# A change to a kernel

A Trainium2 kernel in raw Bass. Each change is traced through the code before it is run; then its result is given, and at the end why.

## The inputs

From the reference program:

~~~python
kernel_name = 'mk_adaln_attn_ffn_d1_seqx_r8_0d0b8c'
~~~

The reference program's inputs, by name, type and shape:

~~~text
x: float32 [64, 32, 512]
itok_B_0_15: int32 [64]
condB_codebook: float32 [64]
L0_cond_weights: float32 [16, 32, 32]
L0_attn_Wq: float32 [512, 4096]
L0_attn_bq: float32 [4096]
L0_attn_Wk: float32 [512, 4096]
L0_attn_bk: float32 [4096]
L0_attn_Wv: float32 [512, 4096]
L0_attn_bv: float32 [4096]
L0_attn_Wo: float32 [4096, 512]
L0_attn_bo: float32 [512]
L0_attn_gq: float32 [4096]
L0_attn_gk: float32 [4096]
L0_cond2_weight: float32 [512, 512]
L0_cond2_scale_log: float32 [512, 4, 1]
L0_cond2_lora_A: float32 [64, 512]
L0_cond2_lora_B: float32 [512, 64]
L0_ffn_A: float32 [8, 16, 512]
L0_ffn_B: float32 [8, 512, 16]
L0_ffn_Wr: float32 [8, 512]
L0_ffn_br: float32 [8]
~~~

## The kernel

This version passes the check below. Parts that the changes do not touch are left out, as marked.

~~~python
from contextlib import ExitStack
import concourse.bass as bass
from concourse import mybir
F32 = mybir.dt.float32
F32R = mybir.dt.float32r
I32 = mybir.dt.int32
ALU = mybir.AluOpType
ACT = mybir.ActivationFunctionType
AX = mybir.AxisListType.X
P = 128
B, C, D = 64, 32, 512
KI = D // P
TOK = B * C
HALF = TOK // 2
NT = TOK // P
NB = P // C
NCH = 4
TC = NT // NCH
CH = TC * P
H = 32
DH = 128
INNER = H * DH
S16 = 16
NP = H // 2
EPS = 1e-6
SCORE_SCALE = 1.0 / DH ** 0.5
G = 4
RANK = 64
LORA_SCALE = 32.0 / RANK
NCODE = 64
E_ = 8
R_ = 16
LR = E_ * R_ + E_
OUT_SCALE = E_ * (32.0 / R_)
BIG = 3.0e38
MAGIC = 12582912.0
LOG2E = 1.4426950408889634
LN2_HI, LN2_LO = 0.693359375, -2.12194440e-4
TAYLOR = [1 / 5040, 1 / 720, 1 / 120, 1 / 24, 1 / 6, 1 / 2, 1.0]
N_QK = 2 * H
N_V = 32
N_ST = N_QK + N_V
QUADS = 8
STEPS = NCH * NP
NG = STEPS // 4
WA = {1: 0, 2: 256, 6: 1024, 5: 1280, 7: 2048, 3: 2560}
WA_LO = {1: 512, 2: 512, 6: 512, 5: 512, 7: 256, 3: 256, 4: 256}
WV = {1: 0, 2: 3072, 5: 1536, 6: 2560, 7: 4096, 4: 5120, 3: 6144}
WV_LO = {1: 512, 2: 1024, 5: 2048, 6: 3584, 7: 4608, 4: 5632, 3: 6656}
def wa_cols(j, h):
    return (3072 + 512 * (h % 2)) if j == 4 else WA[j]
def levels_qk(s):
    return 0 if s < 5 or s > 58 else 2 if s % 6 == 2 else 1
def levels_v(s):
    u = s - N_QK
    if u < 5 or u >= 28:
        return {3: 1, 4: 2, 28: 1}.get(u, 0)
    if u >= 23:
        return 2 if u == 27 else 3
    return (3, 2, 3, 2)[u % 4]
def build(nc, x_nat, x_tr, cond_w, cond_idx, codebook, wqk, wv_in, wo_in, vecs, bo, w2, scale_log,
          lora_a, lora_bt, awr, bmat, br, out_t):
    spill = nc.dram_tensor("score_spill", (H, P, NT * C), F32, kind="Internal").ap()
    v_spill = nc.dram_tensor("v_spill", (NP, NT, P, 2 * DH), F32, kind="Internal").ap()
    with ExitStack() as ctx:
        def sb(name, shape, dt=F32):
            return ctx.enter_context(nc.sbuf_tensor(name, shape, dt))
        def sem(name):
            return ctx.enter_context(nc.semaphore(name))
        vec = sb("vec", [P, H, 5])
# ... lines 71 to 81 left out
        ek = sb("ek", [P, KI * G])
        er = sb("er", [P, KI * G])
        ep = sb("ep", [P, KI * G])
        e2i = sb("e2i", [P, KI * G], I32)
        gscale = sb("gscale", [P, KI * G])
        grec = sb("grec", [P, KI * G])
# ... lines 88 to 96 left out
        snap = sb("snap", [P, 4, 512])
        qreg = sb("qreg", [P, 4096])
        accr = sb("accr", [P, 4096])
        sqst = sb("sqst", [P, 5, 512])
        with ExitStack() as mem_a:
            xs_hi = mem_a.enter_context(nc.sbuf_tensor("xs_hi", [P, 7, 2, HALF], F32R))
            xs_lo = mem_a.enter_context(nc.sbuf_tensor("xs_lo", [P, 7, 2, HALF], F32R))
            with ExitStack() as mem_qk:
                wa = mem_qk.enter_context(nc.sbuf_tensor("wa", [P, 4096], F32R))
                qk = mem_qk.enter_context(nc.sbuf_tensor("qk", [P, 4096], F32))
            with ExitStack() as mem_v:
                wv = mem_v.enter_context(nc.sbuf_tensor("wv", [P, 7168], F32R))
                vo = mem_v.enter_context(nc.sbuf_tensor("vo", [P, 2, 512], F32))
        with ExitStack() as mem_b:
            wo_main = mem_b.enter_context(nc.sbuf_tensor("wo_main", [P, 14, 2, 1024], F32R))
            ot = mem_b.enter_context(nc.sbuf_tensor("ot", [P, 2, 2, 2, CH], F32R))
            wo_tail = mem_b.enter_context(nc.sbuf_tensor("wo_tail", [P, 2, 2, 1024], F32R))
        mixw = qreg[:, 0:2048].rearrange("p (t n) -> p t n", t=NT)
        cw = qreg[0:S16, 2048:3072]
        idx_f = qreg[0:S16, 3072:3136]
        onehot = qreg[0:S16, 3136:3200]
        row_f = qreg[0:S16, 3200:3201]
        x_in = {c: t[:, k * 2048:(k + 1) * 2048].rearrange("p (t f) -> p t f", t=TC)
                for c, t, k in ((0, qk, 0), (2, qk, 1), (1, accr, 0), (3, accr, 1))}
        b12 = (sqst[:, 0, :], snap[:, 2, :])
        tt = ({j: sqst[:, j, :] for j in (1, 2, 3, 4)},
              {j: qreg[:, 1536 + j * 512:2048 + j * 512] for j in (1, 2, 3, 4)})
        blk = {(name, par): qk[:, (2 * i + par) * 512:(2 * i + par + 1) * 512]
               for i, name in enumerate(("q_lo", "q_hi", "k_lo", "k_hi")) for par in range(2)}
        blk["q_lo", 2] = sqst[:, 3, :]
        acc = accr[:, :].rearrange("p (a n) -> p a n", a=2)
# ... lines 128 to 157 left out
        def wo_slot(p):
            return wo_main[:, p] if p < 14 else wo_tail[:, p - 14]
        bank = [ctx.enter_context(nc.psum_tensor(f"bank{i}", [P, 512], F32)) for i in range(8)]
        def bank_a(s):
            return bank[4 - 4 * (s % 2)]
        def bank_b(s):
            return bank[5 - 4 * (s % 2)]
        def bank_c(s):
            return bank[6 - 4 * (s % 2)]
        def values(b):
            return vb_first if b in (1, 3) else vb[b % 2]
        def pv_bank(b, r):
            return bank[4 + 2 * (b % 2) + r]
        def pv_part(b, r, h):
            return pv_bank(b, r)[:, h * 256:(h + 1) * 256].rearrange("p (t n) -> p t n", t=TC)
        def ot_part(o, r):
            return o.rearrange("p (t r n) -> p r t n", t=TC, r=2)[:, r]
        def mix_bank(g, r):
            return bank[4 * (g == 1) + r]
        def mix_block(q, j):
            src = bank[0][q * C:(q + 1) * C, :].rearrange("p (m t j) -> p j t m", m=C // NB, j=NB)[:, j]
            return mixw[j * C:(j + 1) * C, :, j * C + q:(j + 1) * C:NB], src
        ld_cond = sem("ld_cond")
        ld_x = [sem(f"ld_x{c}") for c in range(NCH)]
        ld_vec = sem("ld_vec")
        ld_code = sem("ld_code")
        ld_quant = [sem("ld_quant0"), sem("ld_quant1")]
        ld_awr = sem("ld_awr")
        ld_ffn = sem("ld_ffn")
        ld_raw = sem("ld_raw")
# ... lines 188 to 197 left out
        mix_done = sem("mix_done")
        onehot_done = sem("onehot_done")
        vec_ready = sem("vec_ready")
        chain = sem("chain")
        mixed = sem("mixed")
        x_act = sem("x_act")
        x_dve = sem("x_dve")
# ... lines 205 to 262 left out
        def sq_q_lo(s):
            return 4 * s + 1
        def sq_k_hi(s):
            return 4 * s + 2
        def sq_k_lo(s):
            return 4 * s + 3
        def sq_q_hi(s):
            return 4 * s + 4
        SQ_DIRECT = 8
        N_SQ = 4 * N_QK
        def sq_slot(count):
            return sqst[:, (count - 1 - SQ_DIRECT) % 3, :]
        def acc_of(kind, n):
            return acc[:, kind, n * CH:(n + 1) * CH]
        def quad(s):
            return (s - N_QK) // 4
        block = ctx.enter_context(nc.Block())
        @block.sync
        def _(sp):
            def load_x(c):
                sp.dma_start(x_in[c], x_nat[:, c * TC:(c + 1) * TC, :]).then_inc(ld_x[c], 16)
            sp.dma_start(cw, cond_w).then_inc(ld_cond, 16)
            load_x(0)
            load_x(2)
            sp.dma_start(wraw[:, 0:1024], wqk[0]).then_inc(ld_raw, 16)
            load_x(1)
            load_x(3)
            sp.dma_start(br_sb[:, :], br).then_inc(ld_ffn, 16)
            sp.dma_start(bo_sb[:, :], bo).then_inc(ld_ffn, 16)
            def load_raw(h):
                sp.wait_ge(w_lo[1], h)
                sp.wait_ge(w_lo[4], h)
                sp.wait_ge(s_added[3], h)
                sp.wait_ge(s_added[4], h)
                sp.dma_start(wraw[:, 0:1024], wqk[h]).then_inc(ld_raw, 16)
# ... lines 298 to 333 left out
            def store_v(s, c, done):
                u = s - N_QK
                pair, t0 = 2 * (u // 4) + (c // 10 - 1), 8 * (c % 10 - 1) + 2 * (u % 4)
                sp.wait_ge(done, s + 1)
                sp.dma_start(v_spill[pair, t0:t0 + 2].rearrange("t p n -> p t n"),
                             v_out[c].rearrange("p (t n) -> p t n", t=2)).then_inc(v_stored[c], 16)
            def load_scores(q):
                c, g = q // 4, q % 4
                if q >= 2:
                    sp.wait_ge(pt_ready, 4 * (q - 1))
                sp.dma_start(sc[q % 2].rearrange("p (a n) -> p a n", a=8),
                             spill[8 * g:8 * g + 8, :, c * TC * C:(c + 1) * TC * C].rearrange("a p n -> p a n"))\
                  .then_inc(ld_sc[q % 2], 16)
            def load_v(b):
                if b >= 2:
                    sp.wait_ge(pv_done, b - 1)
                c, p = b // NP, b % NP
                sp.dma_start(values(b), v_spill[p, c * TC:(c + 1) * TC].rearrange("t p n -> p t n"))\
                  .then_inc(ld_v[b % 2], 16)
            def load_wo(p):
                if p >= 2:
                    sp.wait_ge(wo_lo, p - 1)
                sp.dma_start(wo_raw[p % 2], wo_in[p]).then_inc(ld_wo[p % 2], 16)
# ... lines 357 to 403 left out
            def load_res(c):
                if c == 0:
                    sp.wait_ge(low_raw, 2)
                elif c == 1:
                    sp.wait_ge(wo_lo, NP)
                else:
                    sp.wait_ge(stored, 16 * KI * (c - 1))
                sp.dma_start(xr[c % 2], x_tr[:, :, c * CH:(c + 1) * CH]).then_inc(ld_res[c % 2], 16)
            def store_out(c, i):
                sp.wait_ge(fin_done, c * KI + i + 1)
                sp.dma_start(out_t[:, i, c * CH:(c + 1) * CH], xr[c % 2][:, i, :]).then_inc(stored, 16)
# ... lines 415 to 438 left out
            for i in range(KI):
                store_out(NCH - 1, i)
            sp.wait_ge(stored, 16 * NCH * KI)
        @block.tensor
        def _(pe):
            def warm_up(count):
                for _ in range(count):
                    pe.matmul(bank[7][:, 0:P], rqk[:, 0:P], rqk[:, 0:P], start=True, stop=True)
            pe.wait_ge(warm_ready, 1)
            warm_up(6)
            pe.wait_ge(ld_cond, 32)
            pe.wait_ge(onehot_done, 1)
            for m in range(C // NB):
                ins = pe.matmul(bank[0][:, m * B:(m + 1) * B], cw[:, m * P:(m + 1) * P], onehot, start=True, stop=True)
            ins.then_inc(mix_raw, 1)
            warm_up(13)
            def mix(g):
                n, kt = g // 2, g % 2
                for r, (c, i) in enumerate(((n, kt), (n + 2, kt), (n + 2, kt + 2), (n, kt + 2))):
                    pe.wait_ge(ld_x[c], 16)
                    if g >= 2:
                        pe.wait_ge(x_act, 4 if g == 2 else 12)
                        pe.wait_ge(x_dve, 7 if g == 2 else 21)
                    for t in range(TC):
                        ins = pe.matmul(mix_bank(g, r)[:, t * P:(t + 1) * P], x_in[c][:, t, i * P:(i + 1) * P],
                                        mixw[:, c * TC + t, :], start=True, stop=True)
                    ins.then_inc(mixed, 1)
            def lora(ob):
                pe.matmul(bank[7 if ob % 2 else 3][:, :], lbt[ob // 2][:, ob * P:(ob + 1) * P], la[ob // 2],
                          start=True, stop=True).then_inc(lora_done, 1)
            def product(s, j, dst, first):
                k = 0
                if s < N_QK:
# ... lines 472 to 489 left out
            def weights(s, j):
                if s < N_QK:
                    if s % 2 == 0 and j != 2 and j != 5:
                        pe.wait_ge(w_lo[j], s // 2 + 1)
                elif s % 4 == 0:
                    pe.wait_ge(v_lo[j], quad(s) + 1)
            def p1(s):
                weights(s, 1)
                if s < 2:
                    pe.wait_ge(x_act, 8 * s + 5)
                    pe.wait_ge(x_dve, 14 * s + 9)
                elif s <= N_QK + 1:
                    pe.wait_ge(sq_ready, sq_k_lo(s - 2))
                else:
                    pe.wait_ge(c21_done, s - 1)
                product(s, 1, bank_a(s), True)
            def p2(s):
                weights(s, 2)
                if s < 2:
                    pe.wait_ge(x_act, 8 * s + 8)
                    pe.wait_ge(x_dve, 14 * s + 13)
                if s >= 2:
                    pe.wait_ge(c11_done, s - 1)
                product(s, 2, bank_c(s), True)
            def p6(s):
                weights(s, 6)
                if s < 2:
                    pe.wait_ge(t_lo, 8 * s + 7)
                pe.wait_ge(a1_kept, s + 1)
                product(s, 6, bank_a(s), False)
            def p5(s):
                weights(s, 5)
                if s < 2:
                    pe.wait_ge(w_lo[6], 1)
                    pe.wait_ge(t_lo, 8 * s + 5)
                if s >= 2:
                    pe.wait_ge(c12_done, s - 1)
                product(s, 5, bank_b(s), True)
            def p7(s):
                weights(s, 7)
                if s < 2:
                    pe.wait_ge(t_lo, 8 * s + 6)
                pe.wait_ge(a2_kept, s + 1)
                product(s, 7, bank_a(s), False)
            def p4(s):
                weights(s, 4)
                if s < 2:
                    pe.wait_ge(t_lo, 8 * s + 8)
                pe.wait_ge(a3_kept, s + 1)
                product(s, 4, bank_a(s), False)
            def p3(s):
                weights(s, 3)
                pe.wait_ge(c22_done, s + 1)
                product(s, 3, bank_b(s), False)
            def scores(h):
                dst = bank[3 + 4 * (h % 2)]
                if h >= 2:
                    pe.wait_ge(kept, h - 1)
                if h in (2, 3):
                    pe.wait_ge(lora_used, h - 1)
                pe.wait_ge(gq_lo, 2 * h + 2)
                pe.wait_ge(c21_done, 2 * h + 2)
                pe.wait_ge(gq_hi, 2 * h + 2)
                pe.wait_ge(c22_done, 2 * h + 2)
                for n in range(NCH):
                    s, part = 2 * h + n % 2, ("lo", "hi")[n // 2]
                    q, k = blk["q_" + part, s % (3 if part == "lo" else 2)], blk["k_" + part, s % 2]
                    for t in range(TC):
                        for j in range(NB):
                            cols = slice(t * P + j * C, t * P + (j + 1) * C)
                            at = (n * TC + t) * C
                            ins = pe.matmul(dst[j * C:(j + 1) * C, at:at + C], q[:, cols], k[:, cols],
                                            start=True, stop=True)
                ins.then_inc(scored, 1)
# ... lines 564 to 569 left out
                        pe.matmul(bank[3][j * C:(j + 1) * C, t:t + 1], acc[:, 0, cols], ones[:, 0:1], start=True, stop=True)
                for j in range(NB):
                    keys = acc[:, 1, :].rearrange("p (t n) -> p t n", t=NT)[:, :, j * C:(j + 1) * C]
                    ins = pe.matmul(bank[7][j * C:(j + 1) * C, :].rearrange("p (t k) -> p t k", t=NT), ones[:, 0:C], keys,
                                    start=True, stop=True)
                ins.then_inc(stat_done, 1)
            pe.wait_ge(mix_done, NB * NB)
            mix(0)
            mix(1)
            mix(2)
            p1(0)
            p2(0)
            for s in range(N_QK):
                if s == 0:
                    p5(s)
                    p6(s)
                    mix(3)
                    p7(s)
                    p1(s + 1)
                else:
                    p6(s)
                    p5(s)
                    p1(s + 1)
                    p7(s)
                    if s % 2 == 0:
                        scores(s // 2 - 1)
                p2(s + 1)
                if s in (3, 4):
                    pe.wait_ge(ld_quant[0], 48)
                    pe.wait_ge(kept, s - 2)
                    lora(s - 3)
                p4(s)
# ... lines 602 to 685 left out
            def job_bank(c, k):
                return bank[(7, 4, 5, 6, 7, 4, 5)[k] if c == NCH - 1 else (4, 5, 4, 4, 5, 4, 5)[k]]
# ... lines 688 to 707 left out
            def transpose_low(c):
                pe.wait_ge(low_scaled, c + 1)
                for t in range(TC):
                    ins = pe.transpose(job_bank(c, 2)[:, t * P:(t + 1) * P], low_s[:, t, :], ident[:, :])
                ins.then_inc(lowt_raw, 1)
            def expert(c, i):
                if i == 0:
                    pe.wait_ge(ld_ffn, 48)
                    pe.wait_ge(lowt_done, c + 1)
                pe.matmul(job_bank(c, 3 + i)[:, :], b_sb[:, i * P:(i + 1) * P], low_t, start=True, stop=True)\
                  .then_inc(fin_raw, 1)
# ... lines 719 to 744 left out
        def _(act):
# ... lines 746 to 750 left out
            act.activation(qn[:, 0:1], ones[:, 0:1], ACT.Copy)
            def split_qk(g, h):
                col, n, src = {1: (0, 512, 0), 6: (1024, 512, 1024), 7: (2048, 256, 1536), 3: (2560, 256, 1792),
                               4: (3072 + 512 * (h % 2), 256, 768)}[g]
                if g in (1, 4):
                    act.wait_ge(ld_raw, 16 * (h + 1))
                else:
                    act.wait_ge(s_added[{6: 2, 7: 3, 3: 4}[g]], h + 1)
                if g == 4:
                    if h >= 2:
                        act.wait_ge(p_done[4], 2 * h - 2)
                elif h >= 1:
                    act.wait_ge(p_done[{1: 2, 6: 5, 7: 7, 3: 3}[g]], 2 * h)
                act.activation(wa[:, col:col + n], wraw[:, src:src + n], ACT.Copy).then_inc(w_hi[g], 1)
            def split_v(j, q):
                if j in (1, 2):
# ... lines 767 to 780 left out
                    act.wait_ge(p_done[3], N_QK)
                else:
                    act.wait_ge(scored, H)
                act.activation(wv[:, WV[j]:WV[j] + 512], v_raw[j], ACT.Copy).then_inc(v_hi[j], 1)
            act.wait_ge(mix_zero, 1)
            act.wait_ge(mix_raw, 1)
            for q in (2, 3):
                for j in range(NB):
                    dst, src = mix_block(q, j)
                    act.activation(dst, src, ACT.Copy).then_inc(mix_done, 1)
            def x_blocks(g):
                n, kt = g // 2, g % 2
                cols = slice(n * CH, (n + 1) * CH)
                act.wait_ge(mixed, 4 * g + 1)
                act.activation(xs_hi[:, 0, kt, cols], mix_bank(g, 0)[:, :], ACT.Copy).then_inc(x_act, 1)
                act.wait_ge(mixed, 4 * g + 2)
                if g >= 2:
                    act.wait_ge(x_dve, 7 * (g - 2) + 4)
                act.activation(b12[g % 2], mix_bank(g, 1)[:, :], ACT.Copy).then_inc(x_act, 1)
                act.wait_ge(mixed, 4 * g + 3)
                act.activation(xs_hi[:, 2, kt, cols], mix_bank(g, 2)[:, :], ACT.Copy).then_inc(x_act, 1)
                act.wait_ge(mixed, 4 * g + 4)
                act.activation(xs_hi[:, 1, kt, cols], mix_bank(g, 3)[:, :], ACT.Copy).then_inc(x_act, 1)
            def x_differences(g):
                n, kt = g // 2, g % 2
                cols = slice(n * CH, (n + 1) * CH)
                for j, slot, made in ((1, 5, 2), (3, 7, 4), (2, 6, 5), (4, 4, 7)):
                    act.wait_ge(x_dve, 7 * g + made)
                    act.activation(xs_hi[:, slot - 1, kt, cols], tt[g % 2][j], ACT.Copy).then_inc(t_hi, 1)
            def keep_a1(s):
                act.wait_ge(p_done[1], s + 1)
                if s >= 1:
                    act.wait_ge(c11_done, s)
                if s < N_QK:
                    act.activation(a1, bank_a(s)[:, :], ACT.Identity, bias=vec[:, s // 2, 0:1], scale=1.0).then_inc(a1_kept, 1)
                else:
                    act.activation(a1, bank_a(s)[:, :], ACT.Copy).then_inc(a1_kept, 1)
            def keep_a2(s):
                act.wait_ge(p_done[6], s + 1)
                if s >= 2:
                    act.wait_ge(c12_done, s - 1)
                if s < N_QK:
                    act.activation(a2[s % 2], bank_a(s)[:, :], ACT.Identity, bias=vec[:, s // 2, 0:1], scale=1.0).then_inc(a2_kept, 1)
                else:
                    act.activation(a2[s % 2], bank_a(s)[:, :], ACT.Copy).then_inc(a2_kept, 1)
            def keep_a3(s):
                act.wait_ge(p_done[7], s + 1)
                if s >= 1:
                    act.wait_ge(c22_done, s)
                if s < N_QK:
                    act.activation(a3, bank_a(s)[:, :], ACT.Identity, bias=vec[:, s // 2, 1:2], scale=1.0).then_inc(a3_kept, 1)
                else:
                    act.activation(a3, bank_a(s)[:, :], ACT.Copy).then_inc(a3_kept, 1)
            def square(count, kind, n, src, bias):
                if count <= SQ_DIRECT:
                    dst = acc_of(kind, n)
                else:
                    if count > SQ_DIRECT + 3:
                        act.wait_ge(acc_done, count - SQ_DIRECT - 3)
                    dst = sq_slot(count)
                if bias is None:
                    act.activation(dst, src, ACT.Square).then_inc(sq_ready, 1)
                else:
                    act.activation(dst, src, ACT.Square, bias=bias, scale=1.0).then_inc(sq_ready, 1)
            def gain(name, s, ready):
                q = blk[name, s % (3 if name == "q_lo" else 2)]
                act.activation(q, q, ACT.Copy, scale=vec[:, s // 2, 3:4]).then_inc(ready, 1)
            def last_q(s):
                act.wait_ge(c12_done, s + 1)
                square(sq_q_hi(s), 0, s % 2 + 2, blk["q_hi", s % 2], None)
            act.wait_ge(ld_vec, 16)
            x_blocks(0)
            split_qk(1, 0)
            x_differences(0)
            x_blocks(1)
            split_qk(6, 0)
            x_differences(1)
            x_blocks(2)
            split_qk(7, 0)
            split_qk(4, 0)
            keep_a1(0)
            x_differences(2)
            split_qk(3, 0)
            act.wait_ge(vec_ready, 1)
            for s in range(N_QK):
                if s == 0:
                    keep_a2(0)
                    x_blocks(3)
                    x_differences(3)
                else:
                    keep_a2(s)
                    last_q(s - 1)
                    gain("q_hi", s - 1, gq_hi)
                act.wait_ge(c11_done, s + 1)
                square(sq_q_lo(s), 0, s % 2, blk["q_lo", s % 3], None)
                gain("q_lo", s, gq_lo)
                h = s // 2
                if s % 2 == 1 and h + 1 < H:
                    split_qk(6, h + 1)
                elif s % 2 == 0 and s >= 2:
                    split_qk(3, h)
                keep_a3(s)
                if s % 2 == 1 and h + 1 < H:
                    split_qk(7, h + 1)
                if s == N_QK - 1:
                    split_v(5, 0)
                keep_a1(s + 1)
                act.wait_ge(c22_done, s + 1)
# ... lines 889 to 904 left out
            def exponent(q):
                act.wait_ge(sm_shift, q + 1)
                act.activation(sc[q % 2], sc[q % 2], ACT.Exp).then_inc(sm_exp, 1)
# ... lines 908 to 976 left out
            def low_keep(half):
                act.wait_ge(low_raw, half + 1)
                act.activation(lowmat[:, 2 * half:2 * half + 2, :], bank[4 + half][:, 0:2 * LR].rearrange("p (i n) -> p i n", i=2),
                               ACT.Copy).then_inc(low_ready, 1)
            def expert_exp(c):
                act.wait_ge(logit_shift, c + 1)
                act.activation(lex, lex, ACT.Exp).then_inc(logit_exp, 1)
            def keep_lowt(c):
                act.wait_ge(lowt_raw, c + 1)
                if c >= 1:
                    act.wait_ge(fin_raw, KI * c)
                act.activation(low_t, bank[5 if c == NCH - 1 else 4][:, :], ACT.Copy).then_inc(lowt_done, 1)
# ... lines 989 to 1060 left out
            def t_low(g):
                n, kt = g // 2, g % 2
                cols = slice(n * CH, (n + 1) * CH)
                for i, (j, slot) in enumerate(((1, 5), (3, 7), (2, 6), (4, 4))):
                    pool.wait_ge(t_hi, 4 * g + i + 1)
                    pool.tensor_tensor(xs_lo[:, slot - 1, kt, cols], tt[g % 2][j], xs_hi[:, slot - 1, kt, cols].bitcast(F32),
                                       ALU.subtract).then_inc(t_lo, 1)
            def add_square(count, kind, n):
                if count <= SQ_DIRECT:
                    return
                pool.wait_ge(sq_ready, count)
                if count > SQ_DIRECT + 8:
                    pool.wait_ge(acc_done, count - SQ_DIRECT - 8)
                a = acc_of(kind, n)
                pool.tensor_tensor(a, a, sq_slot(count), ALU.add).then_inc(acc_done, 1)
# ... lines 1076 to 1095 left out
            def low_v(j, q):
                pool.wait_ge(v_hi[j], q + 1)
                pool.tensor_tensor(wv[:, WV_LO[j]:WV_LO[j] + 512], v_raw[j], wv[:, WV[j]:WV[j] + 512].bitcast(F32),
                                   ALU.subtract).then_inc(v_lo[j], 1)
            def scale_scores(q):
                pool.wait_ge(ld_sc[q % 2], 16 * (q // 2 + 1))
                c = q // 4
                v = sc[q % 2].rearrange("p (h n) -> p h n", h=8)
                keys = rqk[:, c * TC * C:(c + 1) * TC * C].unsqueeze(1).broadcast_to([P, 8, TC * C])
                pool.tensor_tensor(v, v, keys, ALU.mult).then_inc(sm_scaled, 1)
            def normalise(q):
                pool.wait_ge(sm_rinv, q + 1)
                v = sc[q % 2].rearrange("p (m k) -> p m k", k=C)
                pool.tensor_tensor(v, v, rinv[:, :].unsqueeze(2).broadcast_to([P, C, C]), ALU.mult).then_inc(p_ready, 1)
# ... lines 1110 to 1120 left out
            def low_o(p):
                pool.wait_ge(wo_hi, p + 1)
                pool.tensor_tensor(wo_slot(p)[:, 1, :], wo_raw[p % 2], wo_slot(p)[:, 0, :].bitcast(F32), ALU.subtract)\
                    .then_inc(wo_lo, 1)
# ... lines 1125 to 1138 left out
        def _(dve):
            chained = [0]
            def link(ins):
                chained[0] += 1
                ins.then_inc(chain, 1)
                dve.wait_ge(chain, chained[0])
# ... lines 1145 to 1147 left out
            link(dve.tensor_copy(row_f, row_i[:, :]))
            dve.tensor_scalar(onehot, idx_f, row_f, None, ALU.is_equal).then_inc(onehot_done, 1)
            def low_qk(g, h):
                col, n, src = {1: (0, 512, 0), 6: (1024, 512, 1024), 7: (2048, 256, 1536), 3: (2560, 256, 1792),
                               4: (3072 + 512 * (h % 2), 256, 768)}[g]
                dve.wait_ge(w_hi[g], h + 1)
                dve.tensor_tensor(wa[:, col + n:col + 2 * n], wraw[:, src:src + n], wa[:, col:col + n].bitcast(F32),
                                  ALU.subtract).then_inc(w_lo[g], 1)
            def low_v(j):
                dve.wait_ge(v_hi[j], 1)
                if j in (2, 5, 6):
                    dve.wait_ge(p_done[{2: 5, 5: 7, 6: 4}[j]], N_QK)
                dve.tensor_tensor(wv[:, WV_LO[j]:WV_LO[j] + 512], v_raw[j], wv[:, WV[j]:WV[j] + 512].bitcast(F32),
                                  ALU.subtract).then_inc(v_lo[j], 1)
            def code_steps():
                dve.wait_ge(ld_code, 32)
                link(dve.tensor_reduce(cbmax[:, 0:1], cb[:, :], AX, ALU.max, apply_absolute_value=True))
                link(dve.tensor_scalar(cbmax[:, 0:1], cbmax[:, 0:1], 1e-8, None, ALU.max))
                link(dve.reciprocal(cbmax[:, 1:2], cbmax[:, 0:1]))
                link(dve.tensor_scalar(cb[:, :], cb[:, :], cbmax[:, 1:2], None, ALU.mult))
                link(dve.tensor_tensor(step[:, 0:NCODE - 1], cb[:, 1:NCODE], cb[:, 0:NCODE - 1], ALU.subtract))
                link(dve.tensor_tensor(thr_t[:, 0:NCODE - 1], cb[:, 1:NCODE], cb[:, 0:NCODE - 1], ALU.add))
                link(dve.memset(thr[:, 0:1], -BIG))
                link(dve.memset(thr[:, NCODE:NCODE + 1], BIG))
                link(dve.tensor_scalar(thr[:, 1:NCODE], thr_t[:, 0:NCODE - 1], 0.5, None, ALU.mult))
            def code_order(s):
                while s >= 1:
                    mid, low, high = thr[:, s:NCODE:2 * s], thr[:, 0:NCODE:2 * s], thr[:, 2 * s:NCODE + 1:2 * s]
                    link(dve.tensor_tensor(mid, mid, low, ALU.max))
                    link(dve.tensor_tensor(mid, mid, high, ALU.min))
                    s //= 2
            def code_scales():
                link(dve.tensor_scalar(sl[:, :], sl[:, :], 88.0, -87.0, ALU.min, ALU.max))
                link(dve.tensor_scalar(ek[:, :], sl[:, :], LOG2E, MAGIC, ALU.mult, ALU.add))
                link(dve.tensor_scalar(ek[:, :], ek[:, :], MAGIC, None, ALU.subtract))
                link(dve.scalar_tensor_tensor(out=er[:, :], in0=ek[:, :], scalar=-LN2_HI, in1=sl[:, :], op0=ALU.mult, op1=ALU.add))
                link(dve.scalar_tensor_tensor(out=er[:, :], in0=ek[:, :], scalar=-LN2_LO, in1=er[:, :], op0=ALU.mult, op1=ALU.add))
                link(dve.tensor_scalar(ep[:, :], er[:, :], TAYLOR[0], None, ALU.mult))
                for coef in TAYLOR[1:]:
                    link(dve.scalar_tensor_tensor(out=ep[:, :], in0=ep[:, :], scalar=coef, in1=er[:, :], op0=ALU.add, op1=ALU.mult))
                link(dve.tensor_scalar(ep[:, :], ep[:, :], 1.0, None, ALU.add))
                link(dve.tensor_scalar(ek[:, :], ek[:, :], 127.0, 8388608.0, ALU.add, ALU.mult))
                link(dve.tensor_copy(e2i[:, :], ek[:, :]))
                link(dve.tensor_tensor(gscale[:, :], ep[:, :], e2i[:, :].bitcast(F32), ALU.mult))
                link(dve.reciprocal(grec[:, :], gscale[:, :]))
            dve.wait_ge(mix_raw, 1)
            dve.wait_ge(mix_zero, 1)
            for q in (0, 1):
                for j in range(NB):
                    dst, src = mix_block(q, j)
                    dve.tensor_copy(dst, src).then_inc(mix_done, 1)
            dve.wait_ge(ld_vec, 16)
            dve.tensor_tensor(vec[:, :, 3], vec[:, :, 3], vec[:, :, 4], ALU.mult).then_inc(vec_ready, 1)
            code_steps()
            def x_blocks(g):
                n, kt = g // 2, g % 2
                cols = slice(n * CH, (n + 1) * CH)
                m11, m22, m21 = mix_bank(g, 0)[:, :], mix_bank(g, 2)[:, :], mix_bank(g, 3)[:, :]
                def low(slot, src):
                    dve.tensor_tensor(xs_lo[:, slot - 1, kt, cols], src, xs_hi[:, slot - 1, kt, cols].bitcast(F32),
                                      ALU.subtract).then_inc(x_dve, 1)
                diff = tt[g % 2]
                if g >= 2:
                    dve.wait_ge(t_lo, 4 * (g - 1))
                dve.wait_ge(x_act, 4 * g + 1)
                low(1, m11)
                dve.wait_ge(x_act, 4 * g + 2)
                dve.tensor_tensor(diff[1], b12[g % 2], m11, ALU.subtract).then_inc(x_dve, 1)
                dve.wait_ge(x_act, 4 * g + 3)
                low(3, m22)
                dve.tensor_tensor(diff[3], m22, b12[g % 2], ALU.subtract).then_inc(x_dve, 1)
                dve.wait_ge(x_dve, 7 * g + 2)
                dve.tensor_tensor(diff[2], m22, diff[1], ALU.subtract).then_inc(x_dve, 1)
                dve.wait_ge(x_act, 4 * g + 4)
                low(2, m21)
                dve.wait_ge(x_dve, 7 * g + 5)
                dve.tensor_tensor(diff[4], m21, diff[2], ALU.subtract).then_inc(x_dve, 1)
            def normalised(ob):
                half, at = ob // 2, slice((ob % 2) * D, (ob % 2 + 1) * D)
                rows, kept = qv[half][:, at], update[half][:, at]
                dve.wait_ge(lora_done, ob + 1)
                dve.tensor_scalar(kept, bank[7 if ob % 2 else 3][:, :], LORA_SCALE, None, ALU.mult).then_inc(lora_used, 1)
                dve.wait_ge(lora_used, ob + 1)
                link(dve.tensor_tensor(rows, rows, kept, ALU.add))
                v = rows.rearrange("p (g n) -> p g n", g=G)
                link(dve.tensor_tensor(v, v, grec[:, ob * G:(ob + 1) * G].unsqueeze(2).broadcast_to([P, G, P]), ALU.mult))
            def first_level(half):
                link(dve.tensor_scalar(qf[half], qv[half], 0.0, cb[:, 0:1], ALU.mult, ALU.add))
            def level(half, t):
                link(dve.tensor_scalar(qm, qv[half], thr[:, t + 1:t + 2], step[:, t:t + 1], ALU.is_gt, ALU.mult))
                link(dve.tensor_tensor(qf[half], qf[half], qm, ALU.add))
            def straight_through(half):
                link(dve.tensor_tensor(qf[half], qf[half], qv[half], ALU.subtract))
                link(dve.tensor_tensor(qf[half], qf[half], qv[half], ALU.add))
            def effective(half):
                v = qf[half].rearrange("p (m n) -> p m n", n=P)
                scales = gscale[:, 8 * half:8 * half + 8].unsqueeze(2).broadcast_to([P, 8, P])
                link(dve.tensor_tensor(v, v, scales, ALU.mult))
                dve.tensor_tensor(qf[half], qf[half], update[half], ALU.add).then_inc(w_eff_done, 1)
            def keep_scores(h):
                dve.wait_ge(scored, h + 1)
                if h == 0:
                    dve.wait_ge(t_lo, 16)
                else:
                    dve.wait_ge(spilled, 16 * h)
                dve.tensor_copy(stage, bank[3 + 4 * (h % 2)][:, :]).then_inc(kept, 1)
            def block_11(s):
                dve.wait_ge(p_done[2], s + 1)
                dve.wait_ge(a1_kept, s + 1)
                if s < N_QK:
                    dst = blk["q_lo", s % 3]
                    if s == 2:
                        dve.wait_ge(t_lo, 12)
                else:
                    dst = v_out[11]
                    if s == N_QK:
                        dve.wait_ge(scored, H)
                    else:
                        dve.wait_ge(v_stored[11], 16 * (s - N_QK))
                dve.tensor_tensor(dst, bank_c(s)[:, :], a1, ALU.add).then_inc(c11_done, 1)
            def block_22(s):
                dve.wait_ge(p_done[5], s + 1)
                dve.wait_ge(a3_kept, s + 1)
                if s < N_QK:
                    dst = blk["k_hi", s % 2]
                    if s % 2 == 0:
                        dve.wait_ge(scored, s // 2)
                else:
                    dst = v_out[22]
                    if s > N_QK:
                        dve.wait_ge(v_stored[22], 16 * (s - N_QK))
                dve.tensor_tensor(dst, bank_b(s)[:, :], a3, ALU.add).then_inc(c22_done, 1)
            def block_12(s):
                dve.wait_ge(p_done[3], s + 1)
                dve.wait_ge(a2_kept, s + 1)
                if s < N_QK:
                    dst = blk["q_hi", s % 2]
                else:
                    dst = v_out[12]
                    if s == N_QK:
                        dve.wait_ge(acc_done, N_SQ - SQ_DIRECT)
                    else:
                        dve.wait_ge(v_stored[12], 16 * (s - N_QK))
                dve.tensor_tensor(dst, bank_b(s)[:, :], a2[s % 2], ALU.add).then_inc(c12_done, 1)
            x_blocks(0)
            low_qk(1, 0)
            x_blocks(1)
            low_qk(6, 0)
            x_blocks(2)
            low_qk(7, 0)
            low_qk(4, 0)
            block_11(0)
            x_blocks(3)
            low_qk(3, 0)
            taken = 0
            for s in range(N_QK):
                h = s // 2
                if s >= 1:
                    block_12(s - 1)
                if s == 5:
                    first_level(0)
                if s == 59:
                    straight_through(0)
                if s == 60:
                    effective(0)
                if levels_qk(s):
# ... lines 1314 to 1316 left out
                    low_qk(6, h + 1)
                elif s % 2 == 0 and s >= 2:
                    low_qk(3, h)
                if s == N_QK - 1:
                    low_v(1)
                    low_v(2)
                block_22(s)
                if s % 2 == 0 and s >= 2:
                    keep_scores(s // 2 - 1)
                if s % 2 == 1 and h + 1 < H:
                    low_qk(7, h + 1)
                if s + 1 < N_QK:
                    block_11(s + 1)
                if s in (3, 4):
                    normalised(s - 3)
                if s == 1:
                    code_order(NCODE // 2)
                if s == 2:
                    code_scales()
                if levels_qk(s) == 2:
                    level(0, taken)
                    taken += 1
                if s == N_QK - 1:
                    low_v(5)
                if s == 0:
# ... lines 1342 to 1355 left out
            def inverse_root(a, y, z):
                link(dve.reciprocal(y, y))
                root_step(a, y, z)
            def root_step(a, y, z):
                link(dve.tensor_tensor(z, y, y, ALU.mult))
                link(dve.scalar_tensor_tensor(out=z, in0=z, scalar=-0.5, in1=a, op0=ALU.mult, op1=ALU.mult))
                link(dve.scalar_tensor_tensor(out=y, in0=z, scalar=1.5, in1=y, op0=ALU.add, op1=ALU.mult))
            def variances():
                dve.wait_ge(stat_done, 1)
                dve.wait_ge(spilled, 16 * H)
                dve.tensor_scalar(qv1n[:, :], bank[3][:, 0:NT], 1.0 / INNER, EPS, ALU.mult, ALU.add).then_inc(var_ready, 1)
                dve.tensor_scalar(kv, bank[7][:, :], 1.0 / INNER, EPS, ALU.mult, ALU.add).then_inc(var_ready, 1)
            def norms():
                dve.wait_ge(std_ready, 1)
                inverse_root(qv1n[:, :], qn[:, :], qn2[:, :])
                link(dve.tensor_scalar(qn[:, :], qn[:, :], SCORE_SCALE, None, ALU.mult))
                dve.wait_ge(std_ready, 2)
                link(dve.reciprocal(kn, kn))
            def key_norms():
                root_step(kv, kn, kn2)
                dve.tensor_tensor(rqk[:, :].rearrange("p (t k) -> p t k", k=C), kn.rearrange("p (t k) -> p t k", k=C),
                                  qn[:, :].unsqueeze(2).broadcast_to([P, NT, C]), ALU.mult).then_inc(rqk_ready, 1)
            def shift(q):
                v = sc[q % 2].rearrange("p (m k) -> p m k", k=C)
                dve.wait_ge(sm_scaled, q + 1)
                link(dve.tensor_reduce(mx[:, :], v, AX, ALU.max))
                dve.tensor_tensor(v, v, mx[:, :].unsqueeze(2).broadcast_to([P, C, C]), ALU.subtract).then_inc(sm_shift, 1)
            def invert(q):
                v = sc[q % 2].rearrange("p (m k) -> p m k", k=C)
                dve.wait_ge(sm_exp, q + 1)
                if q >= 1:
                    dve.wait_ge(p_ready, q)
                link(dve.tensor_reduce(rsum[:, :], v, AX, ALU.add))
                dve.reciprocal(rinv[:, :], rsum[:, :]).then_inc(sm_rinv, 1)
# ... lines 1390 to 1464 left out
            def keep_low(c, half):
                dve.wait_ge(rl_done, 2 * c + half + 1)
                src = bank[(7, 4)[half] if c == NCH - 1 else 4 + half]
                dve.tensor_copy(rl[:, 2 * half:2 * half + 2, :], src[:, 0:2 * LR].rearrange("p (t n) -> p t n", t=2))\
                   .then_inc(rl_kept, 1)
            def logits(c):
                dve.wait_ge(rl_kept, 2 * c + 2)
                logit = rl[:, :, E_ * R_:LR]
                link(dve.tensor_tensor(lex, logit, br_sb[:, :].unsqueeze(1).broadcast_to([P, TC, E_]), ALU.add))
                link(dve.tensor_reduce(lmx, lex, AX, ALU.max))
                dve.tensor_tensor(lex, lex, lmx.unsqueeze(2).broadcast_to([P, TC, E_]), ALU.subtract).then_inc(logit_shift, 1)
# ... lines 1476 to 1485 left out
            def add_expert(c, i):
                dve.wait_ge(fin_raw, KI * c + i + 1)
                a = xr[c % 2][:, i, :]
                src = bank[(6, 7, 4, 5)[i] if c == NCH - 1 else 4 + i % 2]
                dve.tensor_tensor(a, src[:, :], a, ALU.add).then_inc(fin_done, 1)
# ... lines 1491 to 1524 left out
def kernel(**inputs):
# ... lines 1526 to 1556 left out
    for name, v in laid.items():
        v = np.ascontiguousarray(v)
        arrays[f"in_{name}"] = v
        args.append(nc.dram_tensor(f"in_{name}", v.shape, mybir.dt.from_np(v.dtype), kind="ExternalInput").ap())
    out = nc.dram_tensor("out_t", (P, KI, TOK), F32, kind="ExternalOutput").ap()
# ... lines 1562 to 1566 left out
~~~

## The check

Each version is built for the chip and then run in the instruction-level simulator with its race detector on. The run must end, and the outputs must be finite and agree with the reference within bounds. A version can fail by a data race, a semaphore race, a deadlock, NaN or inf, wrong values, a read of memory that it has not written, or a refusal by the build. The simulator fills memory that was never written with NaN and refuses most reads of bytes that still belong to an earlier tile. The race detector takes semaphore waits and drains, with what follows from them, as order. Queue order serves between TensorE's matmuls and transposes, except in the row-tile case below; on another engine it does not order a compute instruction's write after an earlier compute instruction's read, whatever the distance. It also counts as data races, when nothing orders them, two engines on one PSUM bank and 32-partition quadrant, reads included; two matmuls from different row tiles of one tiling mode into one bank and quadrant; and two Pool instructions in which different Q7 cores both read or both write the same 16 partitions, the cores being counted from each operand's start partition. A wait on an engine's compute instruction covers its earlier compute instructions. Most reads of SBUF or PSUM bytes last written under another tensor's name are refused, padding included.

## Change 1, to the kernel above

~~~diff
--- before.py
+++ after.py
@@ -118,7 +118,7 @@
         row_f = qreg[0:S16, 3200:3201]
         x_in = {c: t[:, k * 2048:(k + 1) * 2048].rearrange("p (t f) -> p t f", t=TC)
                 for c, t, k in ((0, qk, 0), (2, qk, 1), (1, accr, 0), (3, accr, 1))}
-        b12 = (sqst[:, 0, :], snap[:, 2, :])
+        b12 = (sqst[:, 0, :], snap[:, 2, :], sqst[:, 0, :], qk[:, 3584:4096])
         tt = ({j: sqst[:, j, :] for j in (1, 2, 3, 4)},
               {j: qreg[:, 1536 + j * 512:2048 + j * 512] for j in (1, 2, 3, 4)})
         blk = {(name, par): qk[:, (2 * i + par) * 512:(2 * i + par + 1) * 512]
@@ -174,9 +174,9 @@
             return o.rearrange("p (t r n) -> p r t n", t=TC, r=2)[:, r]
         def mix_bank(g, r):
             return bank[4 * (g == 1) + r]
-        def mix_block(q, j):
-            src = bank[0][q * C:(q + 1) * C, :].rearrange("p (m t j) -> p j t m", m=C // NB, j=NB)[:, j]
-            return mixw[j * C:(j + 1) * C, :, j * C + q:(j + 1) * C:NB], src
+        def mix_block(j):
+            src = bank[0][j * C:(j + 1) * C, :].rearrange("p (m t) -> p t m", m=C)
+            return mixw[j * C:(j + 1) * C, :, j * C:(j + 1) * C], src
         ld_cond = sem("ld_cond")
         ld_x = [sem(f"ld_x{c}") for c in range(NCH)]
         ld_vec = sem("ld_vec")
@@ -279,14 +279,19 @@
         block = ctx.enter_context(nc.Block())
         @block.sync
         def _(sp):
-            def load_x(c):
-                sp.dma_start(x_in[c], x_nat[:, c * TC:(c + 1) * TC, :]).then_inc(ld_x[c], 16)
+            def load_x(c, kt):
+                src = x_nat[:, c * TC:(c + 1) * TC, :].rearrange("p t (a k f) -> p t k a f", a=2, k=2)
+                dst = x_in[c].rearrange("p t (a k f) -> p t k a f", a=2, k=2)
+                sp.dma_start(dst[:, :, kt], src[:, :, kt]).then_inc(ld_x[c], 16)
             sp.dma_start(cw, cond_w).then_inc(ld_cond, 16)
-            load_x(0)
-            load_x(2)
+            load_x(0, 0)
+            load_x(2, 0)
+            load_x(0, 1)
+            load_x(2, 1)
             sp.dma_start(wraw[:, 0:1024], wqk[0]).then_inc(ld_raw, 16)
-            load_x(1)
-            load_x(3)
+            for kt in range(2):
+                load_x(1, kt)
+                load_x(3, kt)
             sp.dma_start(br_sb[:, :], br).then_inc(ld_ffn, 16)
             sp.dma_start(bo_sb[:, :], bo).then_inc(ld_ffn, 16)
             def load_raw(h):
@@ -448,14 +453,16 @@
             warm_up(6)
             pe.wait_ge(ld_cond, 32)
             pe.wait_ge(onehot_done, 1)
-            for m in range(C // NB):
-                ins = pe.matmul(bank[0][:, m * B:(m + 1) * B], cw[:, m * P:(m + 1) * P], onehot, start=True, stop=True)
+            for m in range(C):
+                for j in range(NB):
+                    ins = pe.matmul(bank[0][j * C:(j + 1) * C, m * NT:(m + 1) * NT], cw[:, m * C:(m + 1) * C],
+                                    onehot[:, j:B:NB], start=True, stop=True)
             ins.then_inc(mix_raw, 1)
-            warm_up(13)
+            warm_up(4)
             def mix(g):
                 n, kt = g // 2, g % 2
                 for r, (c, i) in enumerate(((n, kt), (n + 2, kt), (n + 2, kt + 2), (n, kt + 2))):
-                    pe.wait_ge(ld_x[c], 16)
+                    pe.wait_ge(ld_x[c], 16 * (kt + 1))
                     if g >= 2:
                         pe.wait_ge(x_act, 4 if g == 2 else 12)
                         pe.wait_ge(x_dve, 7 if g == 2 else 21)
@@ -573,7 +580,7 @@
                     ins = pe.matmul(bank[7][j * C:(j + 1) * C, :].rearrange("p (t k) -> p t k", t=NT), ones[:, 0:C], keys,
                                     start=True, stop=True)
                 ins.then_inc(stat_done, 1)
-            pe.wait_ge(mix_done, NB * NB)
+            pe.wait_ge(mix_done, NB)
             mix(0)
             mix(1)
             mix(2)
@@ -583,16 +590,19 @@
                 if s == 0:
                     p5(s)
                     p6(s)
+                    p7(s)
                     mix(3)
-                    p7(s)
+                    p4(s)
+                    p3(s)
                     p1(s + 1)
-                else:
-                    p6(s)
-                    p5(s)
-                    p1(s + 1)
-                    p7(s)
-                    if s % 2 == 0:
-                        scores(s // 2 - 1)
+                    p2(s + 1)
+                    continue
+                p6(s)
+                p5(s)
+                p1(s + 1)
+                p7(s)
+                if s % 2 == 0:
+                    scores(s // 2 - 1)
                 p2(s + 1)
                 if s in (3, 4):
                     pe.wait_ge(ld_quant[0], 48)
@@ -784,10 +794,9 @@
                 act.activation(wv[:, WV[j]:WV[j] + 512], v_raw[j], ACT.Copy).then_inc(v_hi[j], 1)
             act.wait_ge(mix_zero, 1)
             act.wait_ge(mix_raw, 1)
-            for q in (2, 3):
-                for j in range(NB):
-                    dst, src = mix_block(q, j)
-                    act.activation(dst, src, ACT.Copy).then_inc(mix_done, 1)
+            for j in (2, 3):
+                dst, src = mix_block(j)
+                act.activation(dst, src, ACT.Copy).then_inc(mix_done, 1)
             def x_blocks(g):
                 n, kt = g // 2, g % 2
                 cols = slice(n * CH, (n + 1) * CH)
@@ -796,7 +805,7 @@
                 act.wait_ge(mixed, 4 * g + 2)
                 if g >= 2:
                     act.wait_ge(x_dve, 7 * (g - 2) + 4)
-                act.activation(b12[g % 2], mix_bank(g, 1)[:, :], ACT.Copy).then_inc(x_act, 1)
+                act.activation(b12[g], mix_bank(g, 1)[:, :], ACT.Copy).then_inc(x_act, 1)
                 act.wait_ge(mixed, 4 * g + 3)
                 act.activation(xs_hi[:, 2, kt, cols], mix_bank(g, 2)[:, :], ACT.Copy).then_inc(x_act, 1)
                 act.wait_ge(mixed, 4 * g + 4)
@@ -854,20 +863,20 @@
             x_differences(0)
             x_blocks(1)
             split_qk(6, 0)
+            split_qk(7, 0)
             x_differences(1)
+            keep_a1(0)
             x_blocks(2)
-            split_qk(7, 0)
+            keep_a2(0)
             split_qk(4, 0)
-            keep_a1(0)
+            split_qk(3, 0)
             x_differences(2)
-            split_qk(3, 0)
+            keep_a3(0)
+            x_blocks(3)
+            x_differences(3)
             act.wait_ge(vec_ready, 1)
             for s in range(N_QK):
-                if s == 0:
-                    keep_a2(0)
-                    x_blocks(3)
-                    x_differences(3)
-                else:
+                if s >= 1:
                     keep_a2(s)
                     last_q(s - 1)
                     gain("q_hi", s - 1, gq_hi)
@@ -879,7 +888,8 @@
                     split_qk(6, h + 1)
                 elif s % 2 == 0 and s >= 2:
                     split_qk(3, h)
-                keep_a3(s)
+                if s >= 1:
+                    keep_a3(s)
                 if s % 2 == 1 and h + 1 < H:
                     split_qk(7, h + 1)
                 if s == N_QK - 1:
@@ -1176,29 +1186,30 @@
                     link(dve.tensor_tensor(mid, mid, low, ALU.max))
                     link(dve.tensor_tensor(mid, mid, high, ALU.min))
                     s //= 2
-            def code_scales():
+            def code_scales(part):
+                if part == 1:
+                    for coef in TAYLOR[4:]:
+                        link(dve.scalar_tensor_tensor(out=ep[:, :], in0=ep[:, :], scalar=coef, in1=er[:, :], op0=ALU.add, op1=ALU.mult))
+                    link(dve.tensor_scalar(ep[:, :], ep[:, :], 1.0, None, ALU.add))
+                    link(dve.tensor_scalar(ek[:, :], ek[:, :], 127.0, 8388608.0, ALU.add, ALU.mult))
+                    link(dve.tensor_copy(e2i[:, :], ek[:, :]))
+                    link(dve.tensor_tensor(gscale[:, :], ep[:, :], e2i[:, :].bitcast(F32), ALU.mult))
+                    link(dve.reciprocal(grec[:, :], gscale[:, :]))
+                    return
                 link(dve.tensor_scalar(sl[:, :], sl[:, :], 88.0, -87.0, ALU.min, ALU.max))
                 link(dve.tensor_scalar(ek[:, :], sl[:, :], LOG2E, MAGIC, ALU.mult, ALU.add))
                 link(dve.tensor_scalar(ek[:, :], ek[:, :], MAGIC, None, ALU.subtract))
                 link(dve.scalar_tensor_tensor(out=er[:, :], in0=ek[:, :], scalar=-LN2_HI, in1=sl[:, :], op0=ALU.mult, op1=ALU.add))
                 link(dve.scalar_tensor_tensor(out=er[:, :], in0=ek[:, :], scalar=-LN2_LO, in1=er[:, :], op0=ALU.mult, op1=ALU.add))
                 link(dve.tensor_scalar(ep[:, :], er[:, :], TAYLOR[0], None, ALU.mult))
-                for coef in TAYLOR[1:]:
+                for coef in TAYLOR[1:4]:
                     link(dve.scalar_tensor_tensor(out=ep[:, :], in0=ep[:, :], scalar=coef, in1=er[:, :], op0=ALU.add, op1=ALU.mult))
-                link(dve.tensor_scalar(ep[:, :], ep[:, :], 1.0, None, ALU.add))
-                link(dve.tensor_scalar(ek[:, :], ek[:, :], 127.0, 8388608.0, ALU.add, ALU.mult))
-                link(dve.tensor_copy(e2i[:, :], ek[:, :]))
-                link(dve.tensor_tensor(gscale[:, :], ep[:, :], e2i[:, :].bitcast(F32), ALU.mult))
-                link(dve.reciprocal(grec[:, :], gscale[:, :]))
+            code_steps()
             dve.wait_ge(mix_raw, 1)
             dve.wait_ge(mix_zero, 1)
-            for q in (0, 1):
-                for j in range(NB):
-                    dst, src = mix_block(q, j)
-                    dve.tensor_copy(dst, src).then_inc(mix_done, 1)
-            dve.wait_ge(ld_vec, 16)
-            dve.tensor_tensor(vec[:, :, 3], vec[:, :, 3], vec[:, :, 4], ALU.mult).then_inc(vec_ready, 1)
-            code_steps()
+            for j in (0, 1):
+                dst, src = mix_block(j)
+                dve.tensor_copy(dst, src).then_inc(mix_done, 1)
             def x_blocks(g):
                 n, kt = g // 2, g % 2
                 cols = slice(n * CH, (n + 1) * CH)
@@ -1212,10 +1223,10 @@
                 dve.wait_ge(x_act, 4 * g + 1)
                 low(1, m11)
                 dve.wait_ge(x_act, 4 * g + 2)
-                dve.tensor_tensor(diff[1], b12[g % 2], m11, ALU.subtract).then_inc(x_dve, 1)
+                dve.tensor_tensor(diff[1], b12[g], m11, ALU.subtract).then_inc(x_dve, 1)
                 dve.wait_ge(x_act, 4 * g + 3)
                 low(3, m22)
-                dve.tensor_tensor(diff[3], m22, b12[g % 2], ALU.subtract).then_inc(x_dve, 1)
+                dve.tensor_tensor(diff[3], m22, b12[g], ALU.subtract).then_inc(x_dve, 1)
                 dve.wait_ge(x_dve, 7 * g + 2)
                 dve.tensor_tensor(diff[2], m22, diff[1], ALU.subtract).then_inc(x_dve, 1)
                 dve.wait_ge(x_act, 4 * g + 4)
@@ -1293,17 +1304,24 @@
             low_qk(1, 0)
             x_blocks(1)
             low_qk(6, 0)
+            low_qk(7, 0)
+            block_11(0)
             x_blocks(2)
-            low_qk(7, 0)
             low_qk(4, 0)
-            block_11(0)
+            low_qk(3, 0)
+            block_22(0)
+            dve.wait_ge(ld_vec, 16)
+            dve.tensor_tensor(vec[:, :, 3], vec[:, :, 3], vec[:, :, 4], ALU.mult).then_inc(vec_ready, 1)
             x_blocks(3)
-            low_qk(3, 0)
             taken = 0
             for s in range(N_QK):
                 h = s // 2
                 if s >= 1:
                     block_12(s - 1)
+                if s == 1:
+                    code_order(NCODE // 2)
+                if s == 2:
+                    code_scales(0)
                 if s == 5:
                     first_level(0)
                 if s == 59:
@@ -1320,7 +1338,8 @@
                 if s == N_QK - 1:
                     low_v(1)
                     low_v(2)
-                block_22(s)
+                if s >= 1:
+                    block_22(s)
                 if s % 2 == 0 and s >= 2:
                     keep_scores(s // 2 - 1)
                 if s % 2 == 1 and h + 1 < H:
@@ -1329,10 +1348,8 @@
                     block_11(s + 1)
                 if s in (3, 4):
                     normalised(s - 3)
-                if s == 1:
-                    code_order(NCODE // 2)
                 if s == 2:
-                    code_scales()
+                    code_scales(1)
                 if levels_qk(s) == 2:
                     level(0, taken)
                     taken += 1
~~~

### Trace

1. Hunks in order.
- `b12` grows to four entries; the new ones are `sqst[:, 0, :]` for g=2 and `qk[:, 3584:4096]` for g=3.
- `mix_block(j)` takes one 32-partition block of `bank[0]`.
- `load_x(c, kt)`: two DMAs per chunk, both adding 16 to `ld_x[c]`.
- PE: 128 small matmuls fill `bank[0]`; the warm-up is shorter; `mix` waits `ld_x[c]` at `16 * (kt + 1)`; `mix_done` is awaited at 4.
- PE s=0: p5, p6, p7, mix(3), p4, p3, p1(1), p2(1), `continue`.
- ACT: two mix copies; `b12[g]`; `split_qk`, `keep_a1/2/3(0)` and `x_blocks` are reordered.
- DVE: `code_scales` splits in two, `code_steps` moves up, there are two mix copies, the `vec` product moves, `block_11(0)` and `block_22(0)` move, `code_order` moves.

2. Mix matmul indices. The old code read cw column m*128 + q*32 + p and sent it to mixw column j*32 + q + 4m, so the cw column is 32*(4m+q) + p. The new `cw[:, m*C:(m+1)*C]`, m in 0..31, gives 32m + p. The old onehot column was 4t + j; `onehot[:, j:B:NB]` picks 4t + j. The output is `bank[0][32j+p, 16m+t]`, and "(m t) -> t m" into `mixw[32j.., :, 32j+m]` agrees. The last m ends at column 512, one bank. Output starts 0/32/64/96 are column tiles of one row tile, so the row-tile conflict does not arise. Every matmul has start=True and none accumulates, so cleared bits do no harm.

3. Mix copies. ACT takes j=2,3 and DVE j=0,1: partitions 64–127 against 0–63, so separate quadrants of bank 0. There are four increments on `mix_done` and the wait is `NB` = 4, the full total. That closes.

4. Do the split loads cover the right columns? "(a k f)" with a=2, k=2, f=128 gives block index i = 2a + k. kt=0 carries blocks 0 and 2, and mix with kt=0 reads i = 0 and 2. kt=1 carries 1 and 3. The coverage is right.

5. Is the count on `ld_x` tied to the right DMA? SP issues `load_x(0, 0)`, `load_x(2, 0)`, `load_x(0, 1)`, `load_x(2, 1)` with no wait between. Both loads of chunk 0 end in `.then_inc(ld_x[c], 16)` on `ld_x[0]`. mix(0), g=0, kt=0, executes `pe.wait_ge(ld_x[0], 16)`. The final value is 32. The value 16 can arise from the first DMA's sixteen engine increments, or from, say, 12 of the first and 4 of the second. The Trainium skill's DMA page says that two DMAs in flight sharing one semaphore let the later one's early completions satisfy the wait for the earlier, with stale partitions observed, and that completion is not FIFO per issuing engine. Does anything hold the second load back? SP has no `wait_ge` between them, and PE never signals SP there. So both are in flight when PE waits at 16. The same holds for `ld_x[2]` at 16 in mix(0), and for `ld_x[1]` and `ld_x[3]` in mix(2), where n=1, kt=0: `for kt in range(2)` issues all four with no wait. mix(1) and mix(3) wait 32, the total, and are sound. The waits at 16 can be met by different increments.

6. Was the shape like this elsewhere? `ld_cond` is awaited at 32 and `ld_code` at 32. `ld_sc`, `ld_wo` and `ld_v` alternate two semaphores, with a wait before reuse. Those printed waits either take a whole total or one slot's load; the 16 on `ld_x` is a partial value of two open loads.

7. Is `b12[3]` safe? `qk[:, 3584:4096]` holds part of chunk 2 and later k_hi parity 1. Chunk 2 is read by mix(0) and mix(1) only; ACT writes `b12[3]` after `mixed` 14, later on PE than both. The next writer, block_22(1), waits `p_done[5]` at 2; p5(1) follows p2(1), which waits `x_dve` 27, past the reads at 23 and 25. `b12[2]` re-uses `sqst[:, 0]`; ACT waits `x_dve` 4, after diff[3] of g=0. Both close.

8. Does the order deadlock? PE runs mix(0..2), p1(0), p2(0), which need `x_dve` 13 from x_blocks(1). DVE block_11(0) needs p2(0) and `a1_kept` 1; ACT's keep_a1(0) follows x_differences(1), which needs only x_blocks(1) on DVE. x_blocks(2) then runs on both, keep_a2(0) needs p6(0), p7(0) needs `a2_kept` 1, and mix(3) needs `x_act` 12 and `x_dve` 21. ACT keep_a3(0) after x_differences(2) needs p7(0). DVE block_22(0) needs `a3_kept` 1; then p3(0) gets `c22_done` 1. mix(3) needs nothing from block_22. p1(1) waits `x_act` 13 and `x_dve` 23, from x_blocks(3), which waits mixed 13 onward. No cycle shows. One dependency is unseen: ACT's `split_qk(7, 0)` now comes before x_differences(1) and waits `s_added[3]`; Pool's order of the adds against t_low(1) is in omitted lines, so nothing is concluded.

9. PSUM reuse. p1(0) into bank 4 waits `x_dve` 9, past both DVE reads of m11 for g=1. p2(0) into bank 6 waits 13, past diff[3] at 11. p1(1) into bank 0 waits 23 and p2(1) into bank 2 waits 27. Each wait covers its readers.

10. Moved DVE work. `code_steps` still waits `ld_code` 32 and uses `link`. `code_scales(0)` at the top of s=2 precedes `code_scales(1)`, and `grec` is first read in normalised(0) at s=3. `code_order` at s=1 precedes the first level at s=5 or later. ACT's gain waits `vec_ready`, and keep_a1(0) reads column 0 of `vec`, which the product does not write. These hold.

11. Weighing. The only fault on the printed lines is step 5: the wait of `ld_x[0]` at 16 while two unordered loads feed it. It is met at mix(0), before any other suspicion, and exists on every schedule because no line orders the loads. The resulting stale read would be a data race too, but the semaphore itself is the fault that the detector should name. The forecast is a semaphore race; the unseen Pool order is a lesser possibility of a deadlock.

Verdict before the run: it fails with a semaphore race (chance of passing: 10 in 100).

### Result

The version failed with a semaphore race.

~~~text
SemaphoreRace: PE (I-1000) waits for semaphore $101 ld_x0 >= 16, which can be met by SP (I-53) (incremented it to 16) and also by SP (I-55) (incremented it to 32): on hardware the wait may pass after either.
~~~

## Trying a fix

Step 5 found it: SP's I-53 and I-55 are the two loads of chunk 0, both raising `ld_x0` ($101), where PE's I-1000 waits for 16. Chunks 1 to 3 share the slip. Each half-load needs its own semaphore; waiting for 32 would undo the split.

~~~diff
--- before.py
+++ after.py
@@ -179,5 +179,5 @@
             return mixw[j * C:(j + 1) * C, :, j * C:(j + 1) * C], src
         ld_cond = sem("ld_cond")
-        ld_x = [sem(f"ld_x{c}") for c in range(NCH)]
+        ld_x = [sem(f"ld_x{c}") for c in range(2 * NCH)]
         ld_vec = sem("ld_vec")
         ld_code = sem("ld_code")
@@ -283,5 +283,5 @@
                 src = x_nat[:, c * TC:(c + 1) * TC, :].rearrange("p t (a k f) -> p t k a f", a=2, k=2)
                 dst = x_in[c].rearrange("p t (a k f) -> p t k a f", a=2, k=2)
-                sp.dma_start(dst[:, :, kt], src[:, :, kt]).then_inc(ld_x[c], 16)
+                sp.dma_start(dst[:, :, kt], src[:, :, kt]).then_inc(ld_x[c + NCH * kt], 16)
             sp.dma_start(cw, cond_w).then_inc(ld_cond, 16)
             load_x(0, 0)
@@ -463,5 +463,5 @@
                 n, kt = g // 2, g % 2
                 for r, (c, i) in enumerate(((n, kt), (n + 2, kt), (n + 2, kt + 2), (n, kt + 2))):
-                    pe.wait_ge(ld_x[c], 16 * (kt + 1))
+                    pe.wait_ge(ld_x[c + NCH * kt], 16)
                     if g >= 2:
                         pe.wait_ge(x_act, 4 if g == 2 else 12)
~~~

Each of the eight semaphores now has one DMA and its full count of 16, so no other increment can meet a wait. PE still waits for all eight loads before the input storage is reused. Four more semaphores should fit, though other allocations are left out. The larger risk is a deadlock hidden so far: `split_qk(7, 0)` now precedes `x_differences(1)`, and Pool's order of adds is not printed. A pass is likelier than not. Chance of passing: 77 in 100.

The patched version passed the check.

The pass in the simulator confirms that the semaphore race is gone and that the feared deadlock does not arise there; the patched version was not run on a chip. The patch cures the fault: each half-load is awaited by its own full count of 16. It keeps the split and its overlap and gives up only four more semaphores. All four chunks are covered, and the printed lines show no other place to mend. The wait of PE for all eight loads holds for each load and its own storage only: `block_11(0)` may write into chunk 0's storage before `mix(3)` waits for the last two loads, those of chunks 1 and 3.

## Why change 1 failed

The deciding rule is that a wait identifies a transfer only when no increment outside it can help to meet the count in place of one of its own. A later DMA's increment is harmless if it is ordered after the wait, or after the increments that the wait counted; here it was ordered after neither.

The Trainium skill's DMA page gives the mechanism: sixteen engines finish independently, and a later DMA's early completions can fill the count. A chip could be harmed: the matmul could read blocks 0 and 2 before they have landed. That page reports stale partitions from this sharing on trn2; this kernel was not run there.

Before the change each chunk had one load, so 16 was the total.

The trace in hindsight. The trace's forecast was right, and step 5 decided it. The kt = 1 waits at 32 were whole totals, as that step says.

Step 8 left open whether Pool's unseen order could deadlock with the earlier `split_qk(7, 0)`. The patched version keeps that order and ends, which settles it for the simulator. Step 6's whole totals for `ld_cond` and `ld_code` rest partly on loads that are not printed.

To carry over. When one DMA is split into several that stay in flight together, check every wait on their shared semaphore: a value below the full sum identifies no particular transfer, so each part that is awaited alone needs its own semaphore, unless the later part is issued only after the earlier part's wait or after its full count has arrived.
